# A change to a kernel

A Trainium2 kernel in raw Bass. Each change is traced through the code before it is run; then its result is given, and at the end why.

## The inputs

The reference program's inputs, by name, type and shape:

~~~text
L0_attn_x: float32 [1, 2048, 128]
L0_attn_Wqkv: float32 [128, 384]
L0_attn_bqkv: float32 [384]
L0_attn_Wout: float32 [128, 128]
L0_attn_bout: float32 [128]
L0_ffn_fast_b: float32 [16, 16]
L0_ffn_w_fc: float32 [512, 128]
L0_ffn_w_proj: float32 [128, 512]
L0_ffn_u: float32 [512, 16]
L0_ffn_v: float32 [16, 128]
L0_ffn_gate: float32 []
L1_attn_Wq: float32 [128, 128]
L1_attn_Wk: float32 [128, 128]
L1_attn_Wv: float32 [128, 128]
L1_attn_Wo: float32 [128, 128]
L1_ffn_wq: float32 [128, 128]
L1_ffn_wk: float32 [128, 128]
L1_ffn_wv: float32 [128, 128]
L1_ffn_wo: float32 [128, 128]
L1_ffn_w_router: float32 [128, 8]
L1_ffn_wg: float32 [8, 128, 384]
L1_ffn_wu: float32 [8, 128, 384]
L1_ffn_wd: float32 [8, 384, 128]
L1_ffn_g1: float32 [128]
L1_ffn_g2: float32 [128]
~~~

## The kernel

This version passes the check below. Parts that the changes do not touch are left out, as marked.

~~~python
from contextlib import ExitStack
import numpy as np
import concourse.bass as bass
from concourse import mybir
P = 128
S = 2048
T = S // P
H, D = 16, 8
HQ = 4
NQ = H // HQ
CH = 512
NC = S // CH
TC = CH // P
E = 8
HID = 384
HC = HID // P
F0 = 512
RANK = 16
STACK = 8 * D
KROWS = 96
Q_PARTS = (0, 1, 2, 0, 1, 2, 0, 1)
# ... lines 22 to 27 stand in the diff
AX = mybir.AxisListType
PAIR_OF_ONES = float(np.array([0x3F803F80], np.uint32).view(np.float32)[0])
FLOOR = -3.0e38
MASKED = -1.0e30
GROUPS = [(c, t) for c in range(NC) for t in range(TC * (c + 1))]
NG = len(GROUPS)
DIAG = [k for k, (c, t) in enumerate(GROUPS) if t >= TC * c]
LAST = [max(k for k, (c, t) in enumerate(GROUPS) if c == cc) for cc in range(NC)]
ALONE, PAIRED = 6, 3
RING = 4
def first_pass_order():
    order, late = [], []
    for cq in range(NC):
        for n, (g, i, kc) in enumerate((g, i, kc) for g in range(HQ) for i in range(TC) for kc in range(cq + 1)):
# ... lines 42 to 48 left out
LEAD = 60
# ... lines 50 to 54 left out
    _, cq, _, i, kc = UNITS[u]
# ... lines 56 to 59 left out
def first_pass_steps():
# ... lines 61 to 70 left out
    total = sum(unit_columns(u) for u in range(LEAD))
# ... lines 72 to 87 left out
class Chain:
    def __init__(self, eng, sem):
        self.eng, self.sem, self.n = eng, sem, 0
    def then(self, ins):
        self.n += 1
        ins.then_inc(self.sem, 1)
        self.eng.wait_ge(self.sem, self.n)
class Core:
    def __init__(self, nc, ctx):
        self.nc, self.ctx = nc, ctx
    def sb(self, name, shape, dt=F32):
        return self.ctx.enter_context(self.nc.sbuf_tensor(name, shape, dt))
    def sem(self, name):
        return self.ctx.enter_context(self.nc.semaphore(name))
    def dram(self, name, shape, dt):
        return self.nc.dram_tensor(name, shape, dt, kind="Internal").ap()
# ... lines 104 to 112 left out
def load(nc, core, tag, pairs):
    landed = core.sem(f"{tag}_landed")
    with nc.Block() as block:
        @block.sync
        def _(sp):
            for dst, src in pairs[0::2]:
                sp.dma_start(dst, src).then_inc(landed, 16)
            sp.wait_ge(landed, 16 * len(pairs))
        @block.scalar
        def _(act):
            for dst, src in pairs[1::2]:
                act.dma_start(dst, src).then_inc(landed, 16)
# ... lines 125 to 128 left out
        def _(pool):
            ch = Chain(pool, made)
            for name, word in (("qs", 0.0), ("ks", PAIR_OF_ONES)):
                ch.then(pool.memset(c[name][STACK:KROWS].rearrange("p a h t -> p (a h t)").bitcast(F32), word))
            ch.then(pool.memset(c["ident"][:], 0.0))
            ch.then(pool.memset(c["identb"][:], 0.0))
            ch.then(pool.memset(c["future"][:], 0.0))
            ch.then(pool.affine_select(out=c["ident"][:], in_=c["ident"][:], compare_op=ALU.not_equal, fill=1.0,
                                       base=0, pattern=[[-1, P]], channel_multiplier=1))
            ch.then(pool.affine_select(out=c["identb"][:], in_=c["identb"][:], compare_op=ALU.not_equal, fill=1.0,
                                       base=0, pattern=[[-1, P]], channel_multiplier=1))
            ch.then(pool.affine_select(out=c["future"][:], in_=c["future"][:], compare_op=ALU.is_ge, fill=MASKED,
                                       base=0, pattern=[[-1, P]], channel_multiplier=1))
def norm_transpose(nc, core, ps, ident, tag, src, tok, cols, rms_gain=None, eps=1e-5):
# ... lines 143 to 150 left out
    with nc.Block() as block:
        @block.vector
        def _(dve):
            ch = Chain(dve, chain)
            for t in range(T):
                last = dve.bn_stats(st[:, t, :], src[:, t, :])
            ch.then(last)
            for t in range(T):
                last = dve.bn_aggr(mv[:, t, :], st[:, t, :])
            ch.then(last)
            if rms_gain is None:
                dve.tensor_scalar(var[:], mv[:, :, 1], eps, None, ALU.add).then_inc(var_ready, 1)
            else:
                ch.then(dve.tensor_tensor(var[:], mv[:, :, 0], mv[:, :, 0], ALU.mult))
                dve.scalar_tensor_tensor(out=var[:], in0=mv[:, :, 1], scalar=eps, in1=var[:],
                                         op0=ALU.add, op1=ALU.add).then_inc(var_ready, 1)
            dve.wait_ge(root_ready, 1)
            ch.then(dve.reciprocal(rstd[:], root[:]))
            for t in range(T):
                if rms_gain is None:
                    dve.tensor_scalar(tok[:, t, :], src[:, t, :], mv[:, t, 0:1], rstd[:, t:t + 1],
                                      ALU.subtract, ALU.mult).then_inc(tok_ready, 1)
                else:
                    dve.scalar_tensor_tensor(out=tok[:, t, :], in0=src[:, t, :], scalar=rstd[:, t:t + 1],
                                             in1=rms_gain[:], op0=ALU.mult, op1=ALU.mult).then_inc(tok_ready, 1)
        @block.scalar
        def _(act):
            act.wait_ge(var_ready, 1)
            act.activation(root[:], var[:], ACT.Sqrt).then_inc(root_ready, 1)
            for n in range(NC):
                act.wait_ge(transposed, n + 1)
                act.copy(cols[:, n * CH:(n + 1) * CH], ps[:, n, :]).then_inc(moved, 1)
        @block.tensor
        def _(pe):
            for t in range(T):
                pe.wait_ge(tok_ready, t + 1)
                ins = pe.transpose(ps[:, t // TC, (t % TC) * P:(t % TC + 1) * P], tok[:, t, :], ident[:])
                if t % TC == TC - 1:
                    ins.then_inc(transposed, 1)
# ... lines 190 to 195 left out
def project_values(pe, ps, cols, wv, ready, free, v):
    for n in range(NC):
        for i in range(TC):
            t = n * TC + i
            ins = pe.matmul(ps[:, 4 + n, i * P:(i + 1) * P], cols[:, t * P:(t + 1) * P], wv, start=True, stop=True)
        ins.then_inc(ready, 1)
def qkv_plain(nc, core, ps, tag, cols, wqkv, bias, bias_v, values, parts_dram):
# ... lines 203 to 207 left out
    vmm, kb, split, stored = core.sem(f"{tag}_vmm"), core.sem(f"{tag}_kb"), core.sem(f"{tag}_split"), core.sem(f"{tag}_stored")
    with nc.Block() as block:
        @block.tensor
        def _(pe):
            for x in range(2):
                for n in range(NC):
                    if x:
                        pe.wait_ge(moved, n + 1)
                    pe.matmul(ps[:, n, :], wqkv[:, x * P:(x + 1) * P], cols[:, n * CH:(n + 1) * CH],
                              start=True, stop=True).then_inc(mm, 1)
            project_values(pe, ps, cols, wqkv[:, 2 * P:3 * P], vmm, None, None)
        @block.scalar
        def _(act):
            act.wait_ge(kb, 1)
            for x in range(2):
                for n in range(NC):
                    act.wait_ge(mm, x * NC + n + 1)
                    act.activation(flat[:, x, n * CH:(n + 1) * CH], ps[:, n, :], ACT.Identity,
                                   bias=(biask[:] if x else bias[:, 0:1]),
                                   scale=(SM_SCALE if x else 1.0)).then_inc(moved, 1)
        @block.vector
        def _(dve):
            ch = Chain(dve, chain)
            dve.tensor_scalar(biask[:], bias[:, 1:2], SM_SCALE, None, ALU.mult).then_inc(kb, 1)
            for x in range(2):
                dve.wait_ge(moved, NC * (x + 1))
                split_parts(dve, ch, flat[:, x, :], parts[:, x], rest[:]).then_inc(split, 1)
            for n in range(NC):
                dve.wait_ge(vmm, n + 1)
                dve.tensor_tensor(values[:, n * TC:(n + 1) * TC, :],
                                  ps[:, 4 + n, :].rearrange("p (a b) -> p a b", a=TC),
                                  bias_v[:].rearrange("p (o b) -> p o b", o=1).to_broadcast([P, TC, P]), ALU.add)
        @block.sync
        def _(sp):
            for x in range(2):
                sp.wait_ge(split, x + 1)
                sp.dma_start(parts_dram[x].rearrange("a p t -> p a t"), parts[:, x]).then_inc(stored, 16)
            sp.wait_ge(stored, 32)
def qkv_rope(nc, core, ps, tag, cols, wq, wqr, wk, wkr, wv, cos, sin, values, finish, k_scale, parts_dram=None,
# ... lines 247 to 250 left out
    vmm, split, stored = core.sem(f"{tag}_vmm"), core.sem(f"{tag}_split"), core.sem(f"{tag}_stored")
    vmoved = core.sem(f"{tag}_vmoved")
    parts = core.sb(f"{tag}_parts", [P, 2, 3, S], BF16) if parts_dram is not None else None
    with nc.Block() as block:
        @block.tensor
        def _(pe):
            for x, (w, wr) in enumerate(((wq, wqr), (wk, wkr))):
                for n in range(NC):
                    u = x * NC + n
                    if u >= 2:
                        pe.wait_ge(used, 2 * (u - 1))
                    for y, ww in enumerate((w, wr)):
                        ins = pe.matmul(ps[:, 2 * (u % 2) + y, :], ww, cols[:, n * CH:(n + 1) * CH],
                                        start=True, stop=True)
                    ins.then_inc(mm, 1)
            project_values(pe, ps, cols, wv, vmm, None, None)
        @block.vector
        def _(dve):
            ch = Chain(dve, chain)
            for x in range(2):
                s = k_scale if x else 1.0
                for n in range(NC):
# ... lines 273 to 275 left out
                    dve.scalar_tensor_tensor(out=flat[:, x, sl], in0=ps[:, 2 * (u % 2), :], scalar=s,
                                             in1=cos[:, sl], op0=ALU.mult, op1=ALU.mult).then_inc(used, 1)
                    dve.scalar_tensor_tensor(out=turn[:, sl], in0=ps[:, 2 * (u % 2) + 1, :], scalar=s,
                                             in1=sin[:, sl], op0=ALU.mult, op1=ALU.mult).then_inc(used, 1)
# ... lines 280 to 283 left out
                else:
                    split_parts(dve, ch, flat[:, x, :], parts[:, x], turn[:]).then_inc(split, 1)
                    dve.wait_ge(split, x + 1)
        @block.scalar
        def _(act):
            for n in range(NC):
                act.wait_ge(vmm, n + 1)
                act.copy(values[:, n * TC:(n + 1) * TC, :],
                         ps[:, 4 + n, :].rearrange("p (a b) -> p a b", a=TC)).then_inc(vmoved, 1)
        if parts_dram is not None:
            @block.sync
            def _(sp):
                for x in range(2):
                    sp.wait_ge(split, x + 1)
                    sp.dma_start(parts_dram[x].rearrange("a p t -> p a t"), parts[:, x]).then_inc(stored, 16)
                sp.wait_ge(stored, 32)
def attention(nc, core, ps, tag, parts_dram, values, c, ctxu, scratch):
    qs, ks = c["qs"], c["ks"]
# ... lines 302 to 311 left out
    nothing = core.sb(f"{tag}_nothing", [P, 8])
# ... lines 313 to 315 left out
    QB = HQ * S
# ... lines 317 to 320 left out
        def _(dve):
            dve.memset(part_max[:], FLOOR)
            dve.memset(ctxu[:, 0, :], 1.0)
            dve.memset(vq[:], 0.0).then_inc(prepared, 1)
            dve.wait_ge(prepared, 1)
            dve.memset(vq[:, :, :, D:D + 1], 1.0)
# ... lines 327 to 344 left out
    with nc.Block() as block:
        @block.sync
        def _(sp):
            def stage(j, buf):
# ... lines 349 to 354 left out
                sp.dma_start(qs2[STACK:STACK + 2, bass.ds(buf * QB, QB)],
                             qs2[STACK + 2:STACK + 4, bass.ds(buf * QB, QB)]).then_inc(staged, 16)
# ... lines 357 to 396 left out
        def _(pe):
            def first_unit(j, buf, u, alone):
                kind, cq = UNITS[u][:2]
                bank = first_bank(u, alone)
# ... lines 401 to 415 left out
                ins = pe.matmul(ps[:, bank, 0:w], qs2[0:KROWS, bass.ds(buf * QB + g * S + cq * CH + i * P, P)],
                                ks2[0:KROWS, bass.ds(buf * QB + g * S + kc * CH, w)], start=True, stop=not diagonal)
                if diagonal:
                    ins = pe.matmul(ps[:, bank, w - P:w], c["identb"][:], c["future"][:], start=False, stop=True)
# ... lines 420 to 428 left out
            def product(j, k):
# ... lines 430 to 436 left out
                for g in range(HQ):
                    ins = pe.matmul(ps[32 * g:32 * g + 32, O0, skip:CH], vq[:, t, g, :],
# ... lines 439 to 475 left out
        def _(act):
            def body(j):
                for k, (cq, t) in enumerate(GROUPS):
                    skip = max(0, t - TC * cq) * P
                    act.wait_ge(pv_done, j * NG + k + 1)
                    for g in range(HQ):
                        act.wait_ge(b_scored, j * HQ * NG + HQ * k + g + 1)
                        act.activation(probs[:, k % RING, g, skip:CH], ps[:, B0 + g, skip:CH],
                                       ACT.Exp).then_inc(exped, 1)
            with act.Fori(0, NQ) as j:
                body(j)
        @block.gpsimd
        def _(pool):
            def mask(j, n):
# ... lines 490 to 493 left out
                wait_apart(pool, exped, j * HQ * NG + HQ * k + 2 * HQ, ticks_pool)
                pool.affine_select(out=tri, in_=tri, compare_op=ALU.is_ge, fill=0.0, base=0,
                                   pattern=[[0, HQ], [1, P]], channel_multiplier=-1).then_inc(masked, 1)
            def scale(j):
                pool.wait_ge(rden_in, j * 64 + 64)
                ctx = ctx2[:, bass.ds(j * S, S)]
                pool.tensor_tensor(ctx, ctx, rrows[:], ALU.mult).then_inc(scaled, 1)
            pool.memset(nothing[:, 0:1], 0.0).then_inc(scaled, 1)
# ... lines 502 to 508 left out
        def _(dve):
            def place_values(j):
                dve.tensor_copy(vq[:, :, :, 0:D],
                                values[:].rearrange("p t (q d) -> p q t d", d=HQ * D)[:, bass.ds(j, 1)]
                                .rearrange("p o t (h d) -> p (o t) h d", h=HQ)).then_inc(v_placed, 1)
            def first_unit(j, alone, u):
                kind, cq = UNITS[u][:2]
                bank = first_bank(u, alone)
                dve.wait_ge(a_scored, j * NU + u + 1)
                if kind == "turn":
# ... lines 519 to 522 left out
                    dve.memset(nothing[:, 1:2], 0.0).then_inc(a_free, 1)
# ... lines 524 to 528 left out
                if (g, i, kc) == (HQ - 1, TC - 1, cq):
# ... lines 530 to 535 left out
                    dve.tensor_tensor(max_parts[:, cq, 1, :], neg_max[:, cq, :], max_parts[:, cq, 0, :],
                                      ALU.subtract).then_inc(neg_ready, 1)
# ... lines 538 to 555 left out
            dve.memset(nothing[:, 2:3], 0.0).then_inc(a_free, PAIRED)
            dve.memset(nothing[:, 3:4], 0.0).then_inc(exped, HQ)
            dve.memset(nothing[:, 4:5], 0.0).then_inc(pv_done, RING)
            dve.memset(nothing[:, 5:6], 0.0).then_inc(ctx_moved, 1)
            dve.memset(nothing[:, 6:7], 0.0).then_inc(max_stored, 16 * NC)
# ... lines 561 to 568 left out
def project_context(nc, core, ps, tag, ctxu, wo, base, out):
    done, chain = core.sem(f"{tag}_done"), core.sem(f"{tag}_read")
    with nc.Block() as block:
        @block.tensor
        def _(pe):
            for n in range(NC):
                for i in range(TC):
                    t = n * TC + i
                    for q in range(NQ):
                        ins = pe.matmul(ps[:, n, i * P:(i + 1) * P], ctxu[:, 1 + q, t * P:(t + 1) * P], wo[:, q, :],
                                        start=(q == 0), stop=(q == NQ - 1))
                ins.then_inc(done, 1)
        @block.vector
        def _(dve):
            for n in range(NC):
                dve.wait_ge(done, n + 1)
                sl = slice(n * TC, (n + 1) * TC)
                dve.tensor_tensor(out[:, sl, :], ps[:, n, :].rearrange("p (a b) -> p a b", a=TC), base[:, sl, :],
                                  ALU.add).then_inc(chain, 1)
def ffn0_weights(nc, core, ps, ident, w_fc, w_proj, fbT, v, uT, gate, fcT, projT):
    G = F0 // P
    sums = core.sb("f0_sums", [P, G + 1])
    scale = core.sb("f0_scale", [P, G + 1])
    half = core.sb("f0_half", [P, 2, G + 1])
    tern = core.sb("f0_tern", [P, 2, F0])
    low = core.sb("f0_low", [P, 2, F0])
    m1 = core.sb("f0_m1", [RANK, P])
    chain, made, small = core.sem("f0_chain"), core.sem("f0_made"), core.sem("f0_small")
    turned, m1_moved, lowrank = core.sem("f0_turned"), core.sem("f0_m1_moved"), core.sem("f0_lowrank")
    wide = [w_fc[:].rearrange("p a b -> p (a b)"), w_proj[:]]
    with nc.Block() as block:
        @block.vector
        def _(dve):
# ... lines 602 to 608 left out
            for x in range(2):
                for g in range(G):
# ... lines 611 to 618 left out
                    dve.tensor_scalar(tern[:, x, sl], tern[:, x, sl], scale[:, s:s + 1], None,
                                      ALU.mult).then_inc(made, 1)
            dve.wait_ge(small, 1)
            dve.tensor_copy(m1[:], ps[0:RANK, 2, 0:P]).then_inc(m1_moved, 1)
            dve.wait_ge(turned, 1)
# ... lines 624 to 629 left out
        def _(pe):
            pe.matmul(ps[0:RANK, 2, 0:P], fbT[:], v[:], start=True, stop=True).then_inc(small, 1)
            for x in range(2):
                for g in range(G):
                    pe.wait_ge(made, x * G + g + 1)
                    ins = pe.transpose(ps[:, x, g * P:(g + 1) * P], tern[:, x, g * P:(g + 1) * P], ident[:])
            ins.then_inc(turned, 1)
            pe.wait_ge(m1_moved, 1)
            pe.matmul(ps[:, 3, :], m1[:], uT[:], start=True, stop=True).then_inc(lowrank, 1)
def ffn0(nc, core, ps, cols, fcT, projT, acc):
    G = F0 // P
    relu = core.sb("ffn0_relu", [P, 2, G, CH])
    up, relued, squared, down, added = (core.sem(f"ffn0_{n}") for n in ("up", "relued", "squared", "down", "added"))
    with nc.Block() as block:
        @block.tensor
        def _(pe):
            for n in range(NC + 1):
                if n < NC:
                    for g in range(G):
                        if n:
                            pe.wait_ge(relued, (n - 1) * G + g + 1)
                        pe.matmul(ps[:, g, :], fcT[:, g * P:(g + 1) * P], cols[:, n * CH:(n + 1) * CH],
                                  start=True, stop=True).then_inc(up, 1)
                if n:
                    m = n - 1
                    pe.wait_ge(squared, n)
                    if m >= 2:
                        pe.wait_ge(added, m - 1)
                    for i in range(TC):
                        for g in range(G):
                            ins = pe.matmul(ps[:, 4 + m % 2, i * P:(i + 1) * P], relu[:, m % 2, g, i * P:(i + 1) * P],
                                            projT[:, g, :], start=(g == 0), stop=(g == G - 1))
                    ins.then_inc(down, 1)
        @block.scalar
        def _(act):
            for n in range(NC):
                if n >= 2:
                    act.wait_ge(down, n - 1)
                for g in range(G):
                    act.wait_ge(up, n * G + g + 1)
                    act.activation(relu[:, n % 2, g, :], ps[:, g, :], ACT.Relu).then_inc(relued, 1)
        @block.vector
        def _(dve):
            for n in range(NC + 1):
                if n < NC:
                    dve.wait_ge(relued, (n + 1) * G)
                    dve.tensor_tensor(relu[:, n % 2], relu[:, n % 2], relu[:, n % 2], ALU.mult).then_inc(squared, 1)
                if n:
                    m = n - 1
                    sl = slice(m * TC, (m + 1) * TC)
                    dve.wait_ge(down, n)
                    dve.tensor_tensor(acc[:, sl, :], ps[:, 4 + m % 2, :].rearrange("p (a b) -> p a b", a=TC),
                                      acc[:, sl, :], ALU.add).then_inc(added, 1)
def linear_attention(nc, core, ps, ident, qk, values, wo, blocks, acc):
# ... lines 684 to 692 left out
    turned, moved, summed, chain, weights, applied, normed, projected, ones_made, added = (core.sem(f"la_{n}") for n in names)
    with nc.Block() as block:
        @block.tensor
        def _(pe):
            for t in range(T):
                ins = pe.transpose(ps[:, t // TC, (t % TC) * P:(t % TC + 1) * P], qk[:, 1, t * P:(t + 1) * P], ident[:])
                if t % TC == TC - 1:
                    ins.then_inc(turned, 1)
# ... lines 701 to 704 left out
            for t in range(T):
                ins = pe.matmul(ps[:, 5, 0:1], ktok[:, t, :], ones[:], start=(t == 0), stop=(t == T - 1))
            ins.then_inc(summed, 1)
            pe.wait_ge(weights, 1)
            for n in range(NC):
# ... lines 710 to 712 left out
                pe.matmul(ps[:, 7, :], vk[:], qk[:, 0, n * CH:(n + 1) * CH], start=True, stop=True).then_inc(applied, 1)
            for n in range(NC):
                pe.wait_ge(normed, n + 1)
                for i in range(TC):
                    t = n * TC + i
                    ins = pe.matmul(ps[:, n, i * P:(i + 1) * P], att[:, t * P:(t + 1) * P], wo[:], start=True, stop=True)
                ins.then_inc(projected, 1)
        @block.scalar
        def _(act):
            for n in range(NC):
                act.wait_ge(turned, n + 1)
                act.copy(ktok[:, n * TC:(n + 1) * TC, :],
                         ps[:, n, :].rearrange("p (a b) -> p a b", a=TC)).then_inc(moved, 1)
        @block.vector
        def _(dve):
            ch = Chain(dve, chain)
            dve.memset(ones[:], 1.0).then_inc(ones_made, 1)
            dve.wait_ge(summed, 1)
            ch.then(dve.tensor_copy(ksum[:], ps[:, 5, 0:1]))
            ch.then(dve.tensor_tensor(vk[:], ps[:, 4, 0:P], blocks[:], ALU.mult))
            dve.tensor_scalar(kden[:], blocks[:], ksum[:, 0:1], None, ALU.mult).then_inc(weights, 1)
            for n in range(NC):
# ... lines 735 to 738 left out
                dve.tensor_tensor(att[:, sl], ps[:, 7, :], rden[:, sl], ALU.mult).then_inc(normed, 1)
            for n in range(NC):
                sl = slice(n * TC, (n + 1) * TC)
                dve.wait_ge(projected, n + 1)
                dve.tensor_tensor(acc[:, sl, :], ps[:, n, :].rearrange("p (a b) -> p a b", a=TC), acc[:, sl, :],
                                  ALU.add).then_inc(added, 1)
def route(nc, core, ps, cols, w_router, order, combine):
    shape = [P, T, E]
    logits, left, pick, first, second, ex = (core.sb(f"rt_{n}", shape) for n in
# ... lines 748 to 755 left out
    with nc.Block() as block:
        @block.tensor
        def _(pe):
            for t in range(T):
                ins = pe.matmul(ps[:, 0, t * E:(t + 1) * E], cols[:, t * P:(t + 1) * P], w_router[:], start=True, stop=True)
            ins.then_inc(scored, 1)
        @block.vector
        def _(dve):
            ch = Chain(dve, chain)
            def one_hot(values, top, out):
                ch.then(dve.tensor_reduce(top[:], values[:], AX.X, ALU.max))
                ch.then(dve.tensor_tensor(pick[:], values[:], wide(top), ALU.is_equal))
                ch.then(dve.tensor_tensor(pick[:], pick[:], order[:], ALU.mult))
# ... lines 769 to 771 left out
            ch.then(dve.tensor_copy(logits[:], ps[:, 0, 0:T * E].rearrange("p (t e) -> p t e", e=E)))
            one_hot(logits, best, first)
            ch.then(dve.scalar_tensor_tensor(out=left[:], in0=first[:], scalar=FLOOR, in1=logits[:],
                                             op0=ALU.mult, op1=ALU.add))
            one_hot(left, best2, second)
            dve.tensor_tensor(ex[:], logits[:], wide(best), ALU.subtract).then_inc(shifted, 1)
            ch.then(dve.tensor_tensor(first[:], first[:], second[:], ALU.add))
            dve.wait_ge(exped, 1)
            ch.then(dve.tensor_tensor(ex[:], ex[:], first[:], ALU.mult))
            ch.then(dve.tensor_reduce(tot[:], ex[:], AX.X, ALU.add))
            ch.then(dve.reciprocal(tot[:], tot[:]))
            ch.then(dve.tensor_tensor(combine[:], ex[:], wide(tot), ALU.mult))
        @block.scalar
# ... lines 785 to 901 stand in the diff
            return [(dst[32 * g:32 * g + D, :, :], wo.rearrange("(q g d) n -> g d q n", q=NQ, g=HQ)[g])
                    for g in range(HQ)]
        def zero(tag, tensors):
            z = core.sem(f"{tag}_zero")
            with nc.Block() as block:
                @block.vector
                def _(dve):
                    for t in tensors:
                        dve.memset(t[:], 0.0).then_inc(z, 1)
        with ExitStack() as ctx0:
            w0 = Core(nc, ctx0)
            wo = w0.sb("wo0", [P, NQ, P])
# ... lines 914 to 916 left out
            with ExitStack() as early:
                e0 = Core(nc, early)
# ... lines 919 to 922 left out
                load(nc, core, "l0", [
                    (x[:], tokens(a["x"])), (wqkv[:], a["Wqkv"]),
# ... lines 925 to 929 left out
                norm_transpose(nc, e0, ps, ident, "n0", x, xn, cols)
                with ExitStack() as proj:
                    qkv_plain(nc, Core(nc, proj), ps, "p0", cols, wqkv, bias, bias_v, values, parts_dram)
                ffn0_weights(nc, e0, ps, ident, w_fc, w_proj, fbT, v, uT, gate, fcT, projT)
                b = core.sem("bout_added")
                with nc.Block() as block:
                    @block.vector
                    def _(dve):
                        for t in range(T):
                            dve.tensor_tensor(x[:, t, :], x[:, t, :], bout[:], ALU.add).then_inc(b, 1)
                ffn0(nc, e0, ps, cols, fcT, projT, x)
            ctxu = w0.sb("ctx0", [P, NQ + 1, S])
# ... lines 942 to 948 stand in the diff
            zero("z1", [wo])
            with ExitStack() as early:
                e1 = Core(nc, early)
                wl = e1.sb("wl", [P, 6, P])
                wf = e1.sb("wf", [P, 5, P])
                g1 = e1.sb("g1", [P, P])
                cos, sin = e1.sb("cos", [P, S]), e1.sb("sin", [P, S])
                blocks = e1.sb("blocks", [P, P])
                load(nc, w1, "l1", [
                    *[(wl[:, i, :], a[n]) for i, n in enumerate(("Wq", "Wq_turned", "Wk", "Wk_turned", "Wv", "Wo"))],
                    *[(wf[:, i, :], a[n]) for i, n in enumerate(("wq", "wq_turned", "wk", "wk_turned", "wv"))],
                    (g1[:], a["g1"].partition_broadcast(P)), (blocks[:], a["blocks"]),
                    (cos[:], a["cos_pairs"]), (sin[:], a["sin_pairs"]), *quad_rows(a["wo"], wo)])
                norm_transpose(nc, e1, ps, ident, "n1", x, xn, cols)
                with ExitStack() as lin:
                    l1 = Core(nc, lin)
                    qk = l1.sb("la_qk", [P, 2, S])
                    qkv_rope(nc, l1, ps, "pl", cols, *(wl[:, i, :] for i in range(5)), cos, sin, values, "relu", 1.0, out=qk)
                    linear_attention(nc, l1, ps, ident, qk, values, wl[:, 5, :], blocks, x)
                load(nc, w1, "l2", [(cos[:], a["cos_halves"]), (sin[:], a["sin_halves"])])
                norm_transpose(nc, e1, ps, ident, "n2", xn, hid, cols, rms_gain=g1, eps=1e-6)
                qkv_rope(nc, e1, ps, "pf", cols, *(wf[:, i, :] for i in range(5)), cos, sin, values, "split", SM_SCALE,
                         parts_dram=parts_dram)
            ctxu = w1.sb("ctx1", [P, NQ + 1, S])
# ... lines 973 to 978 stand in the diff
            order, combine = w2.sb("order", [P, T, E]), w2.sb("combine", [P, T, E])
            s = w2.sem("hid_added")
            load(nc, w2, "l3", [
                (w_router[:], a["w_router"]),
                (g2[:], a["g2"].partition_broadcast(P)), (order[:], a["order"].partition_broadcast(P))])
            norm_transpose(nc, w2, ps, ident, "n3", hid, xn, cols, rms_gain=g2, eps=1e-6)
            with nc.Block() as block:
                @block.vector
# ... lines 987 to 999 stand in the diff
    ang = np.einsum("i,j->ij", t, f)
    cos, sin = np.cos(ang).T, np.sin(ang).T
    head = np.arange(P) % D
    sign_pairs = np.where(head % 2, 1.0, -1.0)[:, None].astype(np.float32)
    sign_halves = np.where(head >= D // 2, 1.0, -1.0)[:, None].astype(np.float32)
    return {"cos_pairs": cos[head // 2], "sin_pairs": sin[head // 2] * sign_pairs,
            "cos_halves": cos[head % (D // 2)], "sin_halves": sin[head % (D // 2)] * sign_halves,
            "blocks": (np.arange(P)[:, None] // D == np.arange(P)[None] // D).astype(np.float32),
            "order": np.tile(E - np.arange(E, dtype=np.float32), (T, 1))}
def kernel(**inputs):
    import concourse.bacc as _bacc
# ... lines 1011 to 1015 left out
    arrays = {
        "x": i["L0_attn_x"][0], "Wqkv": i["L0_attn_Wqkv"], "bqk": i["L0_attn_bqkv"][:2 * P].reshape(2, P).T,
        "bv": i["L0_attn_bqkv"][2 * P:], "Wout": i["L0_attn_Wout"],
        "bout": i["L0_attn_bout"], "fast_bT": i["L0_ffn_fast_b"].T, "w_fc": i["L0_ffn_w_fc"],
# ... lines 1020 to 1037 left out
~~~

## The check

Each version is built for the chip and then run in the instruction-level simulator with its race detector on. The run must end, and the outputs must be finite and agree with the reference within bounds. A version can fail by a data race, a semaphore race, a deadlock, NaN or inf, wrong values, a read of memory that it has not written, or a refusal by the build. The simulator fills memory that was never written with NaN and refuses most reads of bytes that still belong to an earlier tile. The race detector takes semaphore waits and drains, with what follows from them, as order. Queue order serves between TensorE's matmuls and transposes, except in the row-tile case below; on another engine it does not order a compute instruction's write after an earlier compute instruction's read, whatever the distance. It also counts as data races, when nothing orders them, two engines on one PSUM bank and 32-partition quadrant, reads included; two matmuls from different row tiles of one tiling mode into one bank and quadrant; and two Pool instructions in which different Q7 cores both read or both write the same 16 partitions, the cores being counted from each operand's start partition. A wait on an engine's compute instruction covers its earlier compute instructions. Most reads of SBUF or PSUM bytes last written under another tensor's name are refused, padding included.

## Change 1, to the kernel above

~~~diff
--- before.py
+++ after.py
@@ -22,6 +22,7 @@
 K_PARTS = (0, 0, 0, 1, 1, 1, 2, 2)
 SM_SCALE = float(1.0 / np.sqrt(D))
 F32 = mybir.dt.float32
+F32R = mybir.dt.float32r
 BF16 = mybir.dt.bfloat16
 ALU = mybir.AluOpType
 ACT = mybir.ActivationFunctionType
@@ -785,117 +786,192 @@
         def _(act):
             act.wait_ge(shifted, 1)
             act.activation(ex[:], ex[:], ACT.Exp).then_inc(exped, 1)
-def experts(nc, core, ps, cols, wg, wu, wd, combine, acc):
-    silu = core.sb("moe_silu", [P, 2, CH])
-    act_ = core.sb("moe_act", [P, 2, HC, CH])
-    names = ("gu", "silued", "mixed", "down", "added")
-    gu, silued, mixed, down, added = (core.sem(f"moe_{n}") for n in names)
-    W_UNIT = NC * HC
-    wcur = core.sb("moe_wcur", [P, 2, 2 * HID + HC * P])
-    w_placed = [core.sem(f"moe_w_placed{b}") for b in range(2)]
-    none = core.sb("moe_none", [P, 8])
-    combine_by_expert = core.sb("moe_combine", [P, E, T])
-    placed = core.sem("moe_placed")
-    with nc.Block() as block:
-        def weights(b):
-            return wcur[:, b, 0:HID], wcur[:, b, HID:2 * HID], wcur[:, b, 2 * HID:]
+def experts(nc, core, ps, ident, cols, wg, wu, wd, combine, rows_dram, acc, out):
+    W = 2 * HID + HC * P
+    UE = NC * HC
+    G = 3
+    raw = core.sb("moe_raw", [P, 2, W])
+    w_high, w_low = core.sb("moe_w_high", [P, 2, W], F32R), core.sb("moe_w_low", [P, 2, W], F32R)
+    c_high, c_low = core.sb("moe_c_high", [P, S], F32R), core.sb("moe_c_low", [P, S], F32R)
+    spread = core.sb("moe_spread", [P, 2, S])
+    silu, hidden = core.sb("moe_silu", [P, G, CH]), core.sb("moe_hidden", [P, G, CH])
+    h_high, h_low = core.sb("moe_h_high", [P, 2, HC, CH], F32R), core.sb("moe_h_low", [P, 2, HC, CH], F32R)
+    weighted = core.sb("moe_weighted", [P, 2, CH])
+    total = core.sb("moe_total", [P, S])
+    rows = core.sb("moe_rows", [E, S])
+    nothing = core.sb("moe_nothing", [P, 8])
+    names = ("turned", "rows_made", "rows_stored", "split", "gated", "silued", "mixed", "high_made", "low_made",
+             "down", "weigh", "added", "back", "summed", "stored", "c_split", "final")
+    (turned, rows_made, rows_stored, split, gated, silued, mixed, high_made, low_made,
+     down, weigh, added, back, summed, stored, c_split, final) = (core.sem(f"moe_{n}") for n in names)
+    placed = [core.sem(f"moe_placed{b}") for b in range(2)]
+    D0 = 6
+    def three(pe, bank, high, low, x_high, x_low, first, last):
+        pe.matmul(bank, high, x_high, start=first, stop=False)
+        pe.matmul(bank, high, x_low, start=False, stop=False)
+        return pe.matmul(bank, low, x_high, start=False, stop=last)
+    with nc.Block() as block:
+        @block.sync
+        def _(sp):
+            def expert(n, b):
+                one = bass.ds(n, 1)
+                sp.dma_start(raw[:, b, 0:HID], wg[one].rearrange("o d h -> (o d) h")).then_inc(placed[b], 16)
+                sp.dma_start(raw[:, b, HID:2 * HID], wu[one].rearrange("o d h -> (o d) h")).then_inc(placed[b], 16)
+                sp.dma_start(raw[:, b, 2 * HID:].rearrange("p (c d) -> p c d", c=HC),
+                             wd[one].rearrange("o (c p) d -> p (o c) d", p=P)).then_inc(placed[b], 16)
+                return one
+            def spread_row(one, b):
+                sp.dma_start(spread[:, b, :], rows_dram[one].to_broadcast([P, S])).then_inc(placed[b], 16)
+            one = expert(0, 0)
+            for n in range(NC):
+                sp.wait_ge(rows_made, n + 1)
+            sp.dma_start(rows_dram, rows[:]).then_inc(rows_stored, 16)
+            sp.wait_ge(rows_stored, 16)
+            spread_row(one, 0)
+            with sp.Fori(0, E // 2) as pair:
+                e = pair * 2
+                for half in range(2):
+                    sp.wait_ge(added, e * NC + half * NC + 2)
+                    one = expert((e + half + 1) % E, 1 - half)
+                    spread_row(one, 1 - half)
+            for n in range(NC):
+                sp.wait_ge(final, n + 1)
+                sp.dma_start(out[n * CH:(n + 1) * CH, :].rearrange("(t p) d -> p t d", p=P),
+                             acc[:, n * TC:(n + 1) * TC, :]).then_inc(stored, 16)
+            sp.wait_ge(stored, 16 * NC)
         @block.tensor
         def _(pe):
-            def expert(e, half):
-                wgn, wun, _ = weights(half)
-                pe.wait_ge(w_placed[half], e * 24 + 48)
-                for n in range(NC):
-                    for h in range(HC):
-                        u = half * W_UNIT + n * HC + h
-                        b = 2 * (u % 2)
-                        pe.wait_ge(mixed, e * W_UNIT + u + 1)
-                        pe.matmul(ps[:, b, :], wgn[:, h * P:(h + 1) * P], cols[:, n * CH:(n + 1) * CH],
-                                  start=True, stop=True)
-                        pe.matmul(ps[:, b + 1, :], wun[:, h * P:(h + 1) * P], cols[:, n * CH:(n + 1) * CH],
-                                  start=True, stop=True).then_inc(gu, 1)
-                    if n:
-                        down_product(e, half, n - 1)
-                down_product(e, half, NC - 1)
+            for t in range(T):
+                ins = pe.transpose(ps[0:E, t // TC, (t % TC) * P:(t % TC + 1) * P], combine[:, t, :], ident[:])
+                if t % TC == TC - 1:
+                    ins.then_inc(turned, 1)
+            pe.wait_ge(rows_made, NC)
+            pe.wait_ge(c_split, 1)
             def down_product(e, half, n):
                 d = half * NC + n
-                pe.wait_ge(mixed, e * W_UNIT + (d + 1) * HC + 2)
+                pe.wait_ge(low_made, e * UE + HC * (d + 1) + G)
                 pe.wait_ge(added, e * NC + d + 1)
-                _, _, wdn = weights(half)
-                for i in range(TC):
-                    for h in range(HC):
-                        ins = pe.matmul(ps[:, 4 + n % 2, i * P:(i + 1) * P], act_[:, n % 2, h, i * P:(i + 1) * P],
-                                        wdn[:, h * P:(h + 1) * P], start=(h == 0), stop=(h == HC - 1))
+                for h in range(HC):
+                    w = slice(2 * HID + h * P, 2 * HID + (h + 1) * P)
+                    ins = three(pe, ps[:, D0 + n % 2, :], w_high[:, half, w], w_low[:, half, w],
+                                h_high[:, n % 2, h, :], h_low[:, n % 2, h, :], h == 0, h == HC - 1)
                 ins.then_inc(down, 1)
             with pe.Fori(0, E // 2) as pair:
                 e = pair * 2
                 for half in range(2):
-                    expert(e, half)
-        @block.sync
-        def _(sp):
-            with sp.Fori(0, E // 2) as pair:
-                e = pair * 2
-                for half in range(2):
-                    sp.wait_ge(down, e * NC + NC * (half + 1))
-                    wgn, wun, wdn = weights(half)
-                    one = bass.ds(e + half, 1)
-                    sp.dma_start(wgn, wg[one].rearrange("o d h -> (o d) h")).then_inc(w_placed[half], 16)
-                    sp.dma_start(wun, wu[one].rearrange("o d h -> (o d) h")).then_inc(w_placed[half], 16)
-                    sp.dma_start(wdn.rearrange("p (c d) -> p c d", c=HC),
-                                 wd[one].rearrange("o (c p) d -> p (o c) d", p=P)).then_inc(w_placed[half], 16)
+                    pe.wait_ge(split, e + half + 1)
+                    for n in range(NC):
+                        x = slice(n * CH, (n + 1) * CH)
+                        for h in range(HC):
+                            u = half * UE + n * HC + h
+                            pe.wait_ge(mixed, e * UE + u + 1)
+                            for y in range(2):
+                                w = slice(y * HID + h * P, y * HID + (h + 1) * P)
+                                ins = three(pe, ps[:, 2 * (u % G) + y, :], w_high[:, half, w], w_low[:, half, w],
+                                            c_high[:, x], c_low[:, x], True, True)
+                            ins.then_inc(gated, 1)
+                        if n:
+                            down_product(e, half, n - 1)
+                    down_product(e, half, NC - 1)
+            pe.wait_ge(added, E * NC + 2)
+            for t in range(T):
+                ins = pe.transpose(ps[:, t // TC, (t % TC) * P:(t % TC + 1) * P], total[:, t * P:(t + 1) * P], ident[:])
+                if t % TC == TC - 1:
+                    ins.then_inc(back, 1)
         @block.scalar
         def _(act):
+            for n in range(NC):
+                act.wait_ge(turned, n + 1)
+                act.copy(rows[:, n * CH:(n + 1) * CH], ps[0:E, n, :]).then_inc(rows_made, 1)
+            def high(e, u):
+                d = u // HC
+                act.wait_ge(mixed, e * UE + u + 1 + G)
+                if u % HC == 0:
+                    act.wait_ge(down, e * NC + d - 1 + 2 * NC)
+                act.copy(h_high[:, d % 2, u % HC, :], hidden[:, u % G, :]).then_inc(high_made, 1)
             with act.Fori(0, E // 2) as pair:
                 e = pair * 2
-                for u in range(2 * W_UNIT):
-                    act.wait_ge(gu, e * W_UNIT + u + 1)
-                    act.wait_ge(mixed, e * W_UNIT + u + 1)
-                    act.activation(silu[:, u % 2, :], ps[:, 2 * (u % 2), :], ACT.Silu).then_inc(silued, 1)
+                for u in range(2 * UE):
+                    act.wait_ge(gated, e * UE + u + 1)
+                    act.wait_ge(mixed, e * UE + u + 1)
+                    act.activation(silu[:, u % G, :], ps[:, 2 * (u % G), :], ACT.Silu).then_inc(silued, 1)
+                    if u:
+                        high(e, u - 1)
+                high(e, 2 * UE - 1)
+        @block.gpsimd
+        def _(pool):
+            with pool.Fori(0, E // 2) as pair:
+                e = pair * 2
+                for u in range(2 * UE):
+                    h_part = (slice(None), (u // HC) % 2, u % HC)
+                    pool.wait_ge(high_made, e * UE + u + 1)
+                    pool.tensor_tensor(h_low[h_part], hidden[:, u % G, :], h_high[h_part].bitcast(F32),
+                                       ALU.subtract).then_inc(low_made, 1)
         @block.vector
         def _(dve):
+            def split_weights(count, b):
+                dve.tensor_copy(w_high[:, b, :], raw[:, b, :]).then_inc(weigh, 1)
+                dve.wait_ge(weigh, count)
+                dve.tensor_tensor(w_low[:, b, :], raw[:, b, :], w_high[:, b, :].bitcast(F32),
+                                  ALU.subtract).then_inc(split, 1)
             def add(e, half, n):
                 d = half * NC + n
+                x = slice(n * CH, (n + 1) * CH)
                 dve.wait_ge(down, e * NC + d + 1 + 2 * NC)
-                for i in range(TC):
-                    t = n * TC + i
-                    ins = dve.scalar_tensor_tensor(out=acc[:, t, :], in0=ps[:, 4 + n % 2, i * P:(i + 1) * P],
-                                                   scalar=combine2[:, bass.ds(e * T + half * T + t, 1)],
-                                                   in1=acc[:, t, :], op0=ALU.mult, op1=ALU.add)
-                ins.then_inc(added, 1)
-            combine2 = combine_by_expert[:].rearrange("p e t -> p (e t)")
-            dve.memset(none[:, 0:1], 0.0).then_inc(mixed, 2)
-            dve.memset(none[:, 1:2], 0.0).then_inc(added, 2)
-            dve.memset(none[:, 2:3], 0.0).then_inc(down, 2 * NC)
-            dve.tensor_copy(combine_by_expert[:], combine[:].rearrange("p t e -> p e t")).then_inc(placed, 1)
-            dve.wait_ge(placed, 1)
+                dve.tensor_tensor(weighted[:, n % 2, :], ps[:, D0 + n % 2, :], spread[:, half, x],
+                                  ALU.mult).then_inc(c_split, 1)
+                dve.wait_ge(c_split, e * NC + d + 2)
+                dve.tensor_tensor(total[:, x], total[:, x], weighted[:, n % 2, :], ALU.add).then_inc(added, 1)
+            dve.memset(total[:], 0.0)
+            dve.memset(nothing[:, 0:1], 0.0).then_inc(mixed, G)
+            dve.memset(nothing[:, 1:2], 0.0).then_inc(added, 2)
+            dve.memset(nothing[:, 2:3], 0.0).then_inc(down, 2 * NC)
+            dve.memset(nothing[:, 3:4], 0.0).then_inc(low_made, G)
+            dve.tensor_copy(c_high[:], cols[:]).then_inc(summed, 1)
+            dve.wait_ge(summed, 1)
+            dve.tensor_tensor(c_low[:], cols[:], c_high[:].bitcast(F32), ALU.subtract).then_inc(c_split, 1)
+            dve.wait_ge(placed[0], 48)
+            split_weights(1, 0)
             with dve.Fori(0, E // 2) as pair:
                 e = pair * 2
                 for half in range(2):
                     for n in range(NC):
                         for h in range(HC):
-                            u = half * W_UNIT + n * HC + h
-                            dve.wait_ge(silued, e * W_UNIT + u + 1)
-                            if h == 0:
-                                dve.wait_ge(down, e * NC + half * NC + n + 1 + 2 * NC - 2)
-                            dve.tensor_tensor(act_[:, n % 2, h, :], ps[:, 2 * (u % 2) + 1, :], silu[:, u % 2, :],
+                            u = half * UE + n * HC + h
+                            dve.wait_ge(silued, e * UE + u + 1)
+                            dve.wait_ge(low_made, e * UE + u + 1)
+                            dve.tensor_tensor(hidden[:, u % G, :], ps[:, 2 * (u % G) + 1, :], silu[:, u % G, :],
                                               ALU.mult).then_inc(mixed, 1)
                         if n:
                             add(e, half, n - 1)
+                        if n == 1:
+                            dve.wait_ge(placed[1 - half], pair * 64 + 64 * (half + 1))
+                            split_weights(e + half + 2, 1 - half)
                     add(e, half, NC - 1)
+            for n in range(NC):
+                t = slice(n * TC, (n + 1) * TC)
+                dve.wait_ge(back, n + 1)
+                dve.tensor_tensor(acc[:, t, :], ps[:, n, :].rearrange("p (a b) -> p a b", a=TC), acc[:, t, :],
+                                  ALU.add).then_inc(final, 1)
 def build(nc, a, out):
     with ExitStack() as outer:
         core = Core(nc, outer)
         ps = outer.enter_context(nc.psum_tensor("psum", [P, 8, CH], F32))
         c = {"ident": core.sb("ident", [P, P]), "identb": core.sb("identb", [P, P], BF16),
-             "future": core.sb("future", [P, P], BF16),
-             "qs": core.sb("qs", [P, 2, HQ, S], BF16), "ks": core.sb("ks", [P, 2, HQ, S], BF16)}
+             "future": core.sb("future", [P, P], BF16)}
         ident = c["ident"]
         x = core.sb("x", [P, T, P])
         xn = core.sb("xn", [P, T, P])
         cols = core.sb("cols", [P, S])
         values = core.sb("values", [P, T, P])
+        hid = core.sb("hid", [P, T, P])
+        attending = outer.enter_context(ExitStack())
+        stacks = Core(nc, attending)
+        c["qs"], c["ks"] = stacks.sb("qs", [P, 2, HQ, S], BF16), stacks.sb("ks", [P, 2, HQ, S], BF16)
         parts_dram = core.dram("parts", (2, 3, P, S), BF16)
         scratch = [[core.dram(f"maxima{n}", (NQ, NC, 2 * HQ * TC, P), BF16), core.dram(f"sums{n}", (NQ + 1, HQ, S), F32),
                     core.dram(f"rsums{n}", (NQ + 1, HQ, S), F32)] for n in range(2)]
+        rows_dram = core.dram("combine_rows", (E, S), F32)
         def tokens(ap):
             return ap.rearrange("(t p) d -> p t d", p=P)
         def quad_rows(wo, dst):
@@ -942,7 +1018,6 @@
             with ExitStack() as att:
                 attention(nc, Core(nc, att), ps, "a0", parts_dram, values, c, ctxu, scratch[0])
             project_context(nc, w0, ps, "o0", ctxu, wo, x, x)
-        hid = core.sb("hid", [P, T, P])
         with ExitStack() as ctx1:
             w1 = Core(nc, ctx1)
             wo = w1.sb("wo1", [P, NQ, P])
@@ -973,6 +1048,7 @@
             with ExitStack() as att:
                 attention(nc, Core(nc, att), ps, "a1", parts_dram, values, c, ctxu, scratch[1])
             project_context(nc, w1, ps, "o1", ctxu, wo, xn, hid)
+        attending.close()
         with ExitStack() as ctx2:
             w2 = Core(nc, ctx2)
             w_router, g2 = w2.sb("w_router", [P, E]), w2.sb("g2", [P, P])
@@ -987,13 +1063,7 @@
                 def _(dve):
                     dve.tensor_tensor(x[:], x[:], hid[:], ALU.add).then_inc(s, 1)
             route(nc, w2, ps, cols, w_router, order, combine)
-            experts(nc, w2, ps, cols, a["wg"], a["wu"], a["wd"], combine, x)
-            stored = w2.sem("out_stored")
-            with nc.Block() as block:
-                @block.sync
-                def _(sp):
-                    sp.dma_start(tokens(out), x[:]).then_inc(stored, 16)
-                    sp.wait_ge(stored, 16)
+            experts(nc, w2, ps, ident, cols, a["wg"], a["wu"], a["wd"], combine, rows_dram, x, out)
 def shape_tables():
     t = np.arange(S, dtype=np.float32)
     f = (1.0 / 10000.0 ** (np.arange(0, D, 2, dtype=np.float32) / D)).astype(np.float32)
~~~

### Trace

1. The diff, in its order:
- Header: adds `F32R`.
- `experts`: new buffers `raw`, `w_high/w_low`, `c_high/c_low`, `spread`, `silu`, `hidden`, `h_high/h_low`, `weighted`, `total`, `rows`. Seventeen named semaphores, plus `placed[0]` and `placed[1]`.
- SP: loads weights, stores `rows`, broadcasts rows of `rows_dram`, stores the result by chunk.
- PE: transposes `combine` into banks 0-3, runs gate/up products in banks 0-5 (G=3) and down products in banks 6-7, then transposes back.
- ACT: copies `rows`, does Silu, then a `high` copy one unit late. Pool: computes `h_low`. DVE: splits, multiplies, accumulates into `total`, does the final add.
- `build`: `hid` is allocated early, `qs/ks` close before layer 2, the old output store and its `stored` wait go, and the `experts` call changes.

2. Is there space? Bytes per partition in `experts`: raw 9216, w_high+w_low 18432, c_high+c_low 16384, spread 16384, silu+hidden 12288, h_high+h_low 24576, weighted 4096, total 8192, rows 8192, nothing 32. The sum is 117792. The outer tensors take 41984 after `attending.close()` returns 65536. The printed layer-2 tensors are small. This is far below about 208 KiB. `hid` was already live beside the layer 1 attention, so that peak does not grow.

3. Are the operands legal? Pool reads `hidden` and `h_high` and writes `h_low`, all in SBUF. Each matmul writes 512 fp32 columns, which is one bank. High and low operands are written under F32R names, and subtractions read the same tensor by `bitcast(F32)`. `three` gives high·high + high·low + low·high, with one start and one stop per bank group, so the numbers are sound.

4. PSUM reuse. PE waits `mixed >= e*UE+u+1`, with 3 preset. At u=3 that needs 4, so unit 0 has been read by DVE, and by ACT through `silued`. At u=23 it needs 24, so unit 20 is done. Banks 6-7: `added >= d+1` with 2 preset means add d-2 is done. Banks 0-3 are read by ACT for `rows`, and `rows_made >= NC` precedes the products. The bank reuse closes.

5. SBUF rings. DVE writes `hidden[u%3]` after `low_made >= u+1`, so Pool has finished unit u-3, and Pool itself followed ACT's copy. `h_high[d%2]` is rewritten after `down >= d-1+8` with 8 preset, so product d-2 is finished. In `add`, the wait on `c_split` covers earlier DVE work, which orders `total` and `weighted` against their earlier uses.

6. Weights. `weigh` counts 1, then 2 to 9, matching `e + half + 2`. `split` is 1 at entry and `e+half+1` later. Rewriting `w_high[:, 1-half]` at n==1 follows the previous half's `add(…, NC-1)`, whose `down` wait covers PE's reads. SP's reload of buffer 0 waits `added >= 6`, after the four adds of expert 0.

7. `placed[0]` in the prologue: is 48 enough? Three weight DMAs and then `spread_row(one, 0)` all raise it, 64 in total. DVE waits `dve.wait_ge(placed[0], 48)`. SP issues the fourth DMA after `rows_stored`, which says nothing about the weight DMAs having landed. The Trainium skill's DMA page says completion is not FIFO per issuing engine and that in-flight DMAs sharing a semaphore can fill each other's count. Increments of the spread can therefore stand in for a weight DMA. This is a real weakness.

8. Which wait covers `spread[:, 0, :]` for expert 0? `add(0,0,0)` runs at n=1, before the placed wait there, and waits only on `down`. The n==1 wait of half 0 is on `placed[1] >= 64`. `placed[0] >= 128` comes only in half 1. No printed wait orders the first spread DMA before the read in `add(0,0,0)`, so a data race is also open.

9. Does the pipeline cross the half boundary? Pair 0, middle of half 0: PE finishes the gates for n=1 (u=3..5), then runs `down_product(0,0,0)`, which needs `low_made >= 3+3`, i.e. Pool units 0..2. Pool unit 2 needs `high(2)`, which ACT runs after Silu of unit 3. That needs `gated >= 4`, and PE has already given 6. The middle trips move.

10. End of half 0. PE has issued u=0..11, so `gated` is 12. It does `down_product(e, half, NC - 1)` with d=3: `pe.wait_ge(low_made, e * UE + HC * (d + 1) + G)` is 0+12+3 = 15. The preset is 3, so Pool must finish all 12 units, through u=11. Pool's unit 11 waits `high_made >= 12`, which is `high(0, 11)`.

11. Where does ACT run `high(0, 11)`? The loop is one range of 24 units: `for u in range(2 * UE)`, with `if u: high(e, u - 1)`. At u=11 it runs high(10), giving `high_made` = 11. At u=12 it first does `act.wait_ge(gated, e * UE + u + 1)`, which needs 13. The closing `high(e, 2 * UE - 1)` serves only u=23.

12. Can anything else raise `gated` to 13? Only PE's gates for half 1, u=12, which come after `down_product(0,0,3)` in PE's program. The cycle is: PE waits `low_made` 15, Pool waits `high_made` 12, ACT waits `gated` 13, PE. DVE cannot break it. Its only raise of `low_made` is the preset G, and after unit 11 and `add(0,0,2)` it waits in `add(0,0,3)` for `down` 12, with 11 reached. SP then waits `added >= 6`, while the value is 5. All five engines stand.

13. Remaining places. The final `back`/`final` chain waits `added >= E*NC+2` = 34, the right total. The chunked output stores wait on `final`. The tail of half 1 would close through the trailing `high`; only the inner boundary lacks it.

14. Weighing: the hang is certain on every schedule, in the first trip of the expert loop at the boundary between experts 0 and 1. The 48-count and the unguarded first spread row are met earlier in time and could be reported first by the detector, as a semaphore or data race. The cycle of step 12 rests entirely on printed lines and keeps the run from ending whatever the timings. The forecast is a deadlock, with the `placed[0]` races as the main alternative.

Verdict before the run: it deadlocks (chance of passing: 2 in 100).

### Result

The version failed with a semaphore race.

~~~text
SemaphoreRace: SP (I-18150) increments semaphore 248:moe_placed0 from 48 to 64 and is not ordered after DVE (I-18926)'s wait for it >= 48, which can be met by SP (I-18141) (incremented it to 16), SP (I-18142) (incremented it to 32), SP (I-18143) (incremented it to 48) and also by SP (I-18142) (incremented it to 32), SP (I-18143) (incremented it to 48) and this update: on hardware the wait may pass after either.
~~~

## Trying a fix

Step 7 found it: SP's three weight DMAs are I-18141 to I-18143 (16, 32, 48), its spread DMA I-18150 makes 64, and DVE I-18926 waits for 48. Waiting for 64 also closes step 8. Steps 10 to 12 need `high` of unit 11 before Silu 12.

~~~diff
--- before.py
+++ after.py
@@ -896,7 +896,8 @@
                     act.wait_ge(mixed, e * UE + u + 1)
                     act.activation(silu[:, u % G, :], ps[:, 2 * (u % G), :], ACT.Silu).then_inc(silued, 1)
-                    if u:
+                    if u % UE:
                         high(e, u - 1)
-                high(e, 2 * UE - 1)
+                    if u % UE == UE - 1:
+                        high(e, u)
         @block.gpsimd
         def _(pool):
@@ -931,5 +932,5 @@
             dve.wait_ge(summed, 1)
             dve.tensor_tensor(c_low[:], cols[:], c_high[:].bitcast(F32), ALU.subtract).then_inc(c_split, 1)
-            dve.wait_ge(placed[0], 48)
+            dve.wait_ge(placed[0], 64)
             split_weights(1, 0)
             with dve.Fori(0, E // 2) as pair:
~~~

The wait for 64 counts all four DMAs, and SP's spread needs only PE's transposes and ACT's row copies, so no cycle arises. Later loads add 64 each, reaching 320 as waited. ACT now makes `high` of units 11 and 23 before the next half, giving Pool the twelfth unit, `low_made` 15 and then `down` 12. No space is added. The remaining risk is values, or a race in the part of the loop never reached before. Chance of passing: 84 in 100.

The patched version passed the check.

The pass confirms that waiting for 64 removes the reported race, and the run now ends; the patched version was not run on a chip. Neither hunk was tested alone. The patch cures the fault and keeps the change. It gives up two overlaps: `split_weights(1, 0)` now also waits for `rows` and the first spread, and at the boundary between experts ACT finishes `high` of unit 11 before Silu of unit 12.

## Why change 1 failed

The deciding rule is that a wait on DMAs sharing a semaphore proves their data only if it counts in full every DMA whose increment is ordered neither after that wait nor after the increments that the wait counts. The Trainium skill's DMA page supports it. Before the change, PE's `pe.wait_ge(w_placed[half], e * 24 + 48)` counted all three loads of a buffer, and SP's `down` wait held back the next three.

The patched wait counts all four, which cures the ambiguity and does not merely silence the check. A chip could be harmed by the old count too: DVE may read `raw` before all of its weights have landed, though the intervening round trip makes that unlikely. No chip run shows it.

For the second fault, a stage delayed by one unit has to be flushed before the engine waits for work that its consumers' result must release. The first hunk of the patch, in ACT's loop, supplies that flush at each half's end.

The trace in hindsight. Step 14 went wrong: it allowed that the detector could report the `placed[0]` weakness first, yet the forecast was the hang. Step 7 had already found the exact fault. It was assumed that a hang certain on every schedule outranks a race that needs an unlucky one. But the detector judges order, not timing, and nothing printed orders the fourth DMA's increment after DVE's wait or after the three increments that the wait counted. SP issues it before its `Fori`, so the report was equally certain and came before the boundary between experts 0 and 1.

Recounted, steps 9 to 12 hold. The hang is real by the printed lines, but no run showed it, since the check stopped first. The patched version lacks it: `if u % UE == UE - 1` runs `high(e, u)` before the next `gated` wait. Step 8's unguarded first `spread` read also holds, and was not shown by a run; the patched wait for 64 closes it.

To carry over. When a change adds a DMA to a semaphore that a wait reads at a partial count, check that its increment is ordered after that wait, or after the increments that the wait counts. If it is ordered after neither, the ambiguity is reported on any schedule, ahead of a hang that lies further on.
